# A change to a kernel

A Trainium2 kernel in raw Bass. Each change is traced through the code before it is run; then its result is given, and at the end why.

## The inputs

From the reference program:

~~~python
kernel_name = 'mk_conv_preact_d4_conv_nchw48_r2_64373b'
~~~

The reference program's inputs, by name, type and shape:

~~~text
x: float32 [4, 48, 128, 128]
L0_conv_qkv_w: float32 [144, 48, 1, 1]
L0_conv_dw_w: float32 [144, 1, 3, 3]
L0_conv_proj_w: float32 [48, 48, 1, 1]
L0_conv_temperature: float32 [1, 1, 1]
L1_conv_down_w: float32 [48, 48, 5]
L1_conv_down_b: float32 [48]
L1_conv_right_w: float32 [48, 48, 5]
L1_conv_right_b: float32 [48]
L1_conv_left_w: float32 [48, 48, 5]
L1_conv_left_b: float32 [48]
L2_conv_down_w: float32 [48, 48, 5]
L2_conv_down_b: float32 [48]
L2_conv_right_w: float32 [48, 48, 5]
L2_conv_right_b: float32 [48]
L2_conv_left_w: float32 [48, 48, 5]
L2_conv_left_b: float32 [48]
L3_conv_W1: float32 [48, 16]
L3_conv_b1: float32 [16]
L3_conv_gamma: float32 [8]
L3_conv_beta: float32 [8]
L3_conv_dw_w: float32 [8, 1, 3, 3]
L3_conv_dw_b: float32 [8]
L3_conv_pw_w: float32 [8, 8, 1, 1]
L3_conv_pw_b: float32 [8]
L3_conv_W2: float32 [8, 48]
L3_conv_b2: float32 [48]
~~~

## The kernel

This version passes the check below. Parts that the changes do not touch are left out, as marked.

~~~python
from contextlib import ExitStack
import concourse.bass as bass
from concourse import mybir
ALU = mybir.AluOpType
ACT = mybir.ActivationFunctionType
AX = mybir.AxisListType.X
F32 = mybir.dt.float32
ds = bass.ds
NB, C, H, W = 4, 48, 128, 128
HALF = 64
P = HALF + C
LO, HI = slice(0, C), slice(HALF, P)
K2, J2 = H // 2, W // 2
SUB = K2 * J2
IMG = 2 * SUB
COLS = NB * IMG
BN = 512
NSTAT = IMG // BN
GN_EPS = 1e-5
NORM_FLOOR_SQ = 1e-24
IN_ROWS = 16
IN_COLS = IN_ROWS * W
LOADS = H // IN_ROWS
BLK = 8
NBLK = K2 // BLK
ZSUB = (BLK + 2) * J2
PAIRS = 4 * NBLK
QK = 2 * C
STEPS = H - 1
PASSES = 4
CHUNK = 2048
NCH = COLS // CHUNK
PER = IMG // CHUNK
VCH = 2
V_COLS = 5120
TOK = 48
HID = 16
G = HID // 2
TCOLS = H * W * C // 128
TPAIRS = TCOLS // (2 * TOK)
GROUPS = TPAIRS // 4
GW = W + 2
WQ = 16
NQ = W // WQ
LN_EPS = 1e-5
TWO = 2
X_STATS = 1 + NB * LOADS
SLOTS = (0, 2, 5, 8, 11, 14)
N_CONST = 11
N_GATE = 6 + 2 * G
N_SCAN_DMA = 2 + 6 * 10
N_BAND = G * 3 * 5
ATT_LINKS = 8
MLP_LINKS = 10
EARLY = 10
class Chain:
    def __init__(self, eng, sem):
        self.eng, self.sem, self.links, self.turn = eng, sem, 0, None
    def enter(self, turn, rate):
        self.turn, self.rate, self.first = turn, rate, self.links
    def leave(self, turns):
        assert self.links == self.first + self.rate, (self.links - self.first, self.rate)
        self.links, self.turn = self.first + turns * self.rate, None
    def link(self, ins):
        ins.then_inc(self.sem, 1)
        self.links += 1
        self.eng.wait_ge(self.sem, self.links if self.turn is None else self.turn * self.rate + self.links)
def build(nc, x, qkv_t, v_w, dw_t, dw_v, proj_t, temp, scan_w, scan_b,
          w1, b1, gamma, beta, gdw, gdw_b, gpw_t, gpw_b, w2, b2,
          ident_c, group_half_c, group_flat_c, saved, flat, out):
    with ExitStack() as ctx:
        def sb(name, shape):
            return ctx.enter_context(nc.sbuf_tensor(name, shape, F32))
        def sem(name):
            return ctx.enter_context(nc.semaphore(name))
        image = sb("image", [128, COLS])
        identp = sb("identp", [128, 130])
        group_half = sb("group_half", [P, P])
# ... lines 79 to 92 left out
        work = sb("work", [128, 13300])
        ident = identp[:, 1:129]
        image5 = image[0:P, :].rearrange("p (b s k j) -> p b s k j", b=NB, s=2, k=K2)
        def cut(at, dims, parts=128):
            n = 1
            for m in dims:
                n *= m
            v = work[0:parts, at:at + n]
            if len(dims) == 2:
                v = v.rearrange("p (a b) -> p a b", a=dims[0])
            elif len(dims) == 3:
                v = v.rearrange("p (a b c) -> p a b c", a=dims[0], b=dims[1])
            return v
        rows_in = [band[0:P, :, :].rearrange("p a b -> p (a b)")[:, 0:IN_COLS], cut(13300 - IN_COLS, [IN_COLS], P)]
        blk_z = [cut(i * 2 * ZSUB, [2 * ZSUB], P) for i in range(2)]
        blk_n = [cut((2 + i) * 2 * ZSUB, [2 * ZSUB], P) for i in range(2)]
        at = 8 * ZSUB
        qkv_sb = cut(at, [3 * C], P)
        at += 3 * C
        qk_w = [cut(at + i * 6 * QK, [3, 2, QK], P) for i in range(2)]
        at += 12 * QK
        v_taps = cut(at, [9, P], C)
        at += 9 * P
        out_w = [cut(at + i * 3 * P, [3, P], P) for i in range(2)]
        at += 6 * P
        dw_sb = cut(at, [9, 3 * C], P)
        at += 27 * C
        gram = cut(at, [QK], QK)
        gram_d = cut(at + QK, [QK], QK)
        at += 2 * QK
        v_sb, proj_sb, logits, probs, probs_n, mix_t = (cut(at + i * C, [C], C) for i in range(6))
        ones = cut(at + 6 * C, [C], QK)
        at += 7 * C
        dwv_sb, temp_sb, col = cut(at, [9], C), cut(at + 9, [1], C), cut(at + 10, [8], QK)
# ... lines 127 to 132 left out
        back = [cut(i * CHUNK, [CHUNK], P) for i in range(PER)]
# ... lines 134 to 139 left out
        at = 1024
# ... lines 141 to 160 left out
        bank = [ctx.enter_context(nc.psum_tensor(f"bank{i}", [128, 512], F32)) for i in range(8)]
# ... lines 162 to 166 left out
        s_back_gap = sem("s_back_gap")
# ... lines 168 to 171 left out
        s_zero = sem("s_zero")
        s_border = sem("s_border")
        s_load = [sem(f"s_load{i}") for i in range(2)]
        s_split = sem("s_split")
        s_stat = sem("s_stat")
        s_dve = sem("s_dve")
        s_gn_v = sem("s_gn_v")
        s_gn_mm = sem("s_gn_mm")
        s_gn_std = sem("s_gn_std")
        s_gn = sem("s_gn")
        s_wts = sem("s_wts")
        s_stage = sem("s_stage")
        s_qk = sem("s_qk")
        s_qk_sb = sem("s_qk_sb")
        s_gram = sem("s_gram")
        s_sm_v = sem("s_sm_v")
        s_sm_a = sem("s_sm_a")
        s_sm_t = sem("s_sm_t")
        s_outw = sem("s_outw")
        s_conv = sem("s_conv")
        s_x1 = sem("s_x1")
        s_save = [sem(f"s_save{b}") for b in range(NB)]
        s_scan_w = sem("s_scan_w")
        s_scan_c = sem("s_scan_c")
        s_prod = [sem(f"s_prod{g}") for g in range(2)]
        s_state = [sem(f"s_state{g}") for g in range(2)]
# ... lines 198 to 228 left out
        def own_wait(eng, semaphore, value):
            value = eng.compute_val(value)
            eng.wait_ge(s_gap, 2)
            eng.wait_ge(semaphore, value)
        SCANS = [(True, False, 0, False), (False, False, 0, True), (True, True, 1, False), (False, True, 2, False)]
        def line(g, along_w, at):
            b = slice(2 * g, 2 * g + 2)
            return image5[:, b, at % 2, :, at // 2] if along_w else image5[:, b, at % 2, at // 2, :]
        def step_at(forward, n):
            return (n, n + 1) if forward else (STEPS - n, STEPS - 1 - n)
        def natural(eng, bp, q, m, a, half):
            src, lanes = (LO, HI)[half], (LO, HI)[a]
            o = nat[m % 2][lanes, :].rearrange("p (k s j q) -> p s k j q", k=BLK, s=2, j=J2)
            i0 = image5[src, ds(2 * bp + a, 1), :, ds(q * PER * BLK + m * BLK, BLK), :]
            i1 = back[m][src, a * 2 * BN:(a + 1) * 2 * BN]
            return eng.tensor_tensor(o[:, :, :, :, half], i0.rearrange("p b s k j -> p (b s) k j"),
                                     i1.rearrange("p (s k j) -> p s k j", s=2, k=BLK), ALU.add)
        def hidden_views(i):
            return (hid[:, i * 512:(i + 1) * 512].rearrange("p (g t c) -> p t g c", g=4, t=4),
                    bank[2 + i][:, :].rearrange("p (t g c) -> p t g c", t=4, g=4))
        TAPS = [(LO, 0, 0, 1), (LO, 1, 0, 0), (HI, 0, 0, 2), (HI, 1, 0, 1), (LO, 1, 1, 2), (HI, 0, 1, 0)]
        def conv_rows(sub):
            return [(0, 1, -1), (1, 0, 0), (2, 1, 0)] if sub == 0 else [(0, 0, 0), (1, 1, 0), (2, 0, 1)]
        @block.sync
        def _(sp):
            rows = x.rearrange("b c h w -> b c (h w)")
            sp.wait_ge(s_gap, 2)
            with sp.Fori(0, NB) as b:
                with sp.Fori(0, LOADS // 2) as q:
                    for m in range(2):
                        sp.wait_ge(s_split, b * LOADS + q * 2 + m + 1)
                        src = rows[ds(b, 1), :, ds(q * 2 * IN_COLS + m * IN_COLS, IN_COLS)]
                        sp.dma_start(rows_in[m][LO, :], src.rearrange("b c n -> (b c) n")).then_inc(s_load[m], 16)
                        src = rows[ds(b, 1), :, ds(q * 2 * IN_COLS + m * IN_COLS + 1, IN_COLS - 1)]
                        sp.dma_start(rows_in[m][HI, 0:IN_COLS - 1],
# ... lines 264 to 292 left out
            for i in range(2):
                sp.wait_ge(s_x1, TWO + (NB - 1) * 2 * NBLK + (i + 1) * NBLK)
                for half, rows in enumerate((LO, HI)):
                    dst, src = (v.rearrange("p (s n) -> p s n", s=2)[:, :, i * SUB // 2:(i + 1) * SUB // 2]
                                for v in (saved[0][half, :, (NB - 1) * IMG:], image[rows, (NB - 1) * IMG:]))
                    sp.dma_start(dst, src).then_inc(s_save[NB - 1], 16)
            for b in range(NB):
                sp.wait_ge(s_save[b], 64 if b == NB - 1 else 32)
            sp.wait_ge(s_back_gap, PER)
            def bring(c):
                for half, rows in enumerate((LO, HI)):
                    sp.dma_start(back[c % PER][rows, :],
                                 saved[0][half, :, c * CHUNK:(c + 1) * CHUNK]).then_inc(s_back[c % PER], 16)
            def save_columns(b, c0, c1):
                for half, rows in enumerate((LO, HI)):
                    sp.dma_start(saved[1][half, :, b * IMG + c0:b * IMG + c1],
                                 image[rows, b * IMG + c0:b * IMG + c1]).then_inc(s_save[b], 16)
            for c in range(PER):
                bring(c)
# ... lines 312 to 323 left out
            for b in range(NB):
                sp.wait_ge(s_save[b], 128 if b == NB - 1 else 64)
            with sp.Fori(0, NB // 2) as bp:
                with sp.Fori(0, NBLK // PER) as q:
                    for m in range(PER):
                        sp.wait_ge(s_res, bp * NBLK + PER * q + (m + 1))
                        sp.wait_ge(s_res_p, bp * NBLK + PER * q + (m + 1))
                        for half, rows in enumerate((LO, HI)):
                            kept_rows = saved[1][half].rearrange("p (b s n) -> p b s n", b=NB, s=2)
                            src = kept_rows[:, ds(2 * bp, 2), :, ds(q * PER * BN + m * BN, BN)]
                            sp.dma_start(back[m][rows, :].rearrange("p (a n) -> p a n", a=4),
                                         src.rearrange("p b s n -> p (b s) n")).then_inc(s_back[m], 16)
            for b in range(NB):
                for m in range(2):
# ... lines 338 to 343 left out
            def residual(b):
                sp.wait_ge(s_xn, b + 1)
                sp.dma_start(toks[:, b, :].rearrange("p (c w) -> p c w", c=C), grid[b]).then_inc(s_res3[b % 2], 16)
            residual(0)
            residual(1)
            for b in range(NB):
                if b + 2 < NB:
                    sp.wait_ge(s_b2, b + 1)
                    residual(b + 2)
                sp.wait_ge(s_add, TWO + (b + 1) * 2 * NQ)
                sp.dma_start(grid_out[b], toks[:, b, :].rearrange("p (c w) -> p c w", c=C)).then_inc(s_out, 16)
            sp.wait_ge(s_out, 16 * NB)
        @block.gpsimd
        def _(pool):
            pool_chain = Chain(pool, s_pool)
            def ms(v, value):
                pool_chain.link(nc.gpsimd.memset(v, value))
            for s, n in ((s_split, TWO), (s_qk_sb, TWO), (s_gram, TWO), (s_x1, TWO), (s_res, PER), (s_res_p, PER),
                         (s_conv, 2 * NBLK), (s_qk, 4), (s_swap, 1), (s_add, TWO), (s_flat[0], 32), (s_flat[1], 32)):
                pool.sem_inc(s, n)
            for m in range(2):
                nc.gpsimd.memset(rows_in[m][32:HALF, :], 0.0).then_inc(s_gap, 1)
            pool.wait_ge(s_gap, 2)
            for m in range(2):
                ms(blk_n[m], 0.0)
                nc.gpsimd.memset(blk_z[m], 0.0).then_inc(s_border, 1)
                pool.wait_ge(s_border, m + 1)
            ms(ones, 1.0)
            ms(zero_row, 0.0)
            ms(qk_w[0], 0.0)
            ms(qk_w[1], 0.0)
            ms(v_taps, 0.0)
            ms(out_w[0], 0.0)
            nc.gpsimd.memset(out_w[1], 0.0).then_inc(s_zero, 1)
            pool.wait_ge(s_zero, 1)
            ms(scan_bias[:, :], 0.0)
            nc.gpsimd.memset(scan_wt[:, :, :, :], 0.0).then_inc(s_scan_w, 1)
            pool.wait_ge(s_scan_w, 1)
            pool.wait_ge(s_split, TWO + NB * LOADS)
            pool.wait_ge(s_const, 16 * N_CONST)
            pool.wait_ge(s_gate_w, 16 * N_GATE)
            n = 0
            for c in range(G):
                for dx in range(3):
                    for dy in range(3):
                        tap = gdw_sb[:, c * 9 + dy * 3 + dx:c * 9 + dy * 3 + dx + 1]
                        if dy:
                            pool.wait_ge(s_band, n)
                            ins = nc.gpsimd.tensor_scalar(band_tmp[dy - 1], identp[:, dy:dy + 128], tap, None, ALU.mult)
                            ins.then_inc(s_band, 1)
                            pool.wait_ge(s_band, n + 1)
                            nc.gpsimd.tensor_tensor(band[:, c * 3 + dx, :], band[:, c * 3 + dx, :], band_tmp[dy - 1],
                                                    ALU.add).then_inc(s_band, 1)
                            n += 2
                        else:
                            nc.gpsimd.tensor_scalar(band[:, c * 3 + dx, :], identp[:, 0:128], tap, None,
                                                    ALU.mult).then_inc(s_band, 1)
                            n += 1
            assert n == N_BAND
            for g in range(2):
                pool.wait_ge(s_state[g], 1)
            pool.wait_ge(s_band, N_BAND)
            for m in range(PER):
                nc.gpsimd.memset(back[m][32:HALF, :], 0.0).then_inc(s_back_gap, 1)
            pool.wait_ge(s_back_gap, PER)
            pool.wait_ge(s_swap, 6 * K2 + 1)
            for g in range(2):
                pool.wait_ge(s_state[g], PASSES * STEPS + 1)
            with pool.Fori(0, NB) as b:
                for m in range(VCH, PER):
                    pool.wait_ge(s_back[m], b * 32 + 32)
                    dst = image[0:P, ds(b * IMG + m * CHUNK, CHUNK)]
                    nc.gpsimd.tensor_tensor(dst, dst, back[m], ALU.add).then_inc(s_kept_p, 1)
            pool.wait_ge(s_swap, 2 * 6 * K2 + 1)
            for g in range(2):
                pool.wait_ge(s_state[g], 2 * (PASSES * STEPS + 1))
            with pool.Fori(0, NB // 2) as bp:
                with pool.Fori(0, NBLK // PER) as q:
                    for m in range(PER):
                        pool.wait_ge(s_back[m], bp * (NBLK * 8) + q * 32 + (32 * NB + 32))
                        pool.wait_ge(s_flat[m % 2], bp * (NBLK * 16) + q * 64 + (m // 2 * 32 + 32))
                        natural(nc.gpsimd, bp, q, m, 1, 1).then_inc(s_res_p, 1)
            pool.wait_ge(s_flat[0], 32 + 32 * NCH // 2)
            pool.wait_ge(s_flat[1], 32 + 32 * NCH // 2)
            ms(w1_sb, 0.0)
            ms(n_pad, 0.0)
            for m in range(2):
                nc.gpsimd.memset(x_t[m][96:128, :], 1.0).then_inc(s_gate_zero, 1)
            pool.wait_ge(s_gate_zero, 2)
            pool.dma_start(w1_sb[0:TOK, 0:HID], w1).then_inc(s_gate_const, 16)
# ... lines 434 to 436 left out
            pool.wait_ge(s_band, N_BAND)
            nc.gpsimd.tensor_copy(s1[:, 0:WQ], ident[:, 0:WQ]).then_inc(s_band, 1)
            n = N_BAND + 1
            for c in range(1, G):
# ... lines 441 to 457 left out
        def _(act):
# ... lines 459 to 464 left out
            for dst, src in consts:
                act.dma_start(dst, src).then_inc(s_const, 16)
            def split(c):
                m, b, k0 = c % 2, c // LOADS, c % LOADS * BLK
                act.wait_ge(s_load[m], 32 * (c // 2 + 1))
                src = rows_in[m].rearrange("p (k s j q) -> p s k j q", k=BLK, s=2, j=J2)[:, :, :, :, 0]
                nc.scalar.copy(image5[:, b, :, k0:k0 + BLK, :], src).then_inc(s_split, 1)
            for c in range(LOADS):
                split(c)
            def deviation(r, c0=0, c1=NB):
                act.wait_ge(s_gn_v, 3 * r + 3)
                nc.scalar.activation(gn_std[:, c0:c1], gn_var[:, c0:c1], ACT.Sqrt).then_inc(s_gn_std, 1)
            deviation(0, 0, 1)
            def stage(b, n, m):
                for sub in range(2):
                    kk0, rows = 1 - sub, BLK + 1
                    top = isinstance(n, int) and n == 0 and sub == 1
                    bottom = isinstance(n, int) and n == NBLK - 1 and sub == 0
                    if top or bottom:
                        o = sub * ZSUB + (0 if top else BLK + 1) * J2
                        nc.scalar.copy(blk_z[m][:, o:o + J2], zero_row)
                        nc.scalar.copy(blk_n[m][:, o:o + J2], zero_row)
                        rows = BLK
                        kk0 += top
                    for buf, part, d, e in ((blk_z, slice(0, P), (0, J2), (0, J2)),
                                            (blk_n, LO, (0, J2 - 1), (1, J2)), (blk_n, HI, (1, J2), (0, J2 - 1))):
                        dst = buf[m][part, sub * ZSUB + kk0 * J2:sub * ZSUB + (kk0 + rows) * J2]
                        src = image5[part, ds(b, 1), sub, ds(n * BLK - 1 + kk0, rows), e[0]:e[1]]
                        last = nc.scalar.activation(dst.rearrange("p (k j) -> p k j", j=J2)[:, :, d[0]:d[1]],
                                                    src.rearrange("p b k j -> p (b k) j"), ACT.Identity,
                                                    bias=gn_shift[part, ds(b, 1)], scale=gn_scale[part, ds(b, 1)])
                last.then_inc(s_stage, 1)
            def norms(b):
                act.wait_ge(s_sm_v, 5 * b + 1)
                nc.scalar.activation(col[:, 2:3], col[:, 1:2], ACT.Sqrt).then_inc(s_sm_a, 1)
            def exponentials(b):
                act.wait_ge(s_sm_v, 5 * b + 3)
                nc.scalar.activation(probs, logits, ACT.Exp, bias=col[0:C, 5:6],
                                     accum_out=col[0:C, 6:7]).then_inc(s_sm_a, 1)
# ... lines 504 to 513 left out
            with act.Fori(0, NB - 1) as b:
                for n in range(2):
                    own_wait(act, s_conv, b * 2 * NBLK + (2 * NBLK - 2 + 2 * n))
                    own_wait(act, s_qk, b * PAIRS + (PAIRS + 4 * n))
                    stage(b + 1, n, n)
                norms(b)
                own_wait(act, s_qk, b * PAIRS + (PAIRS + 8))
                stage(b + 1, 2, 0)
                exponentials(b)
                own_wait(act, s_qk, b * PAIRS + (PAIRS + 12))
                stage(b + 1, 3, 1)
                with act.Fori(2, NBLK // 2 - 1) as h:
                    for u in range(2):
                        own_wait(act, s_qk, b * PAIRS + 8 * h + (PAIRS + 4 * u))
                        stage(b + 1, 2 * h + u, u)
                for n in range(NBLK - 2, NBLK):
                    own_wait(act, s_qk, b * PAIRS + (PAIRS + 4 * n))
                    stage(b + 1, n, n % 2)
                for n in range(2):
                    own_wait(act, s_qk, b * PAIRS + (2 * PAIRS + 4 * n))
                    stage(b, n, n)
                with act.Fori(1, NBLK // 2 - 1) as h:
                    for u in range(2):
                        own_wait(act, s_conv, b * 2 * NBLK + 4 * h + (2 * NBLK + 2 * u - 2))
                        stage(b, 2 * h + u, u)
                for n in range(NBLK - 2, NBLK):
                    own_wait(act, s_conv, b * 2 * NBLK + (2 * NBLK + 2 * n - 2))
                    stage(b, n, n % 2)
            def normalise(layer, b, c0, c1):
                act.wait_ge(s_gn, 2 * layer + 3 + b // 2)
                act.wait_ge(s_save[b], (layer + 1) * (64 if b == NB - 1 else 32))
                v = image[0:P, b * IMG + c0:b * IMG + c1]
                return nc.scalar.activation(v, v, ACT.Identity, bias=gn_shift[0:P, b:b + 1],
                                            scale=gn_scale[0:P, b:b + 1])
            norms(NB - 1)
            exponentials(NB - 1)
            for n in range(NBLK):
                act.wait_ge(s_conv, (NB - 1 if n < 2 else NB) * 2 * NBLK + 2 * n - 2)
                stage(NB - 1, n, n % 2)
                if n == 1:
                    deviation(2, 0, 2)
                elif n < 6 and n:
                    last = normalise(0, n // 2 - 1, n % 2 * SUB, (n % 2 + 1) * SUB)
            last.then_inc(s_state[0], 1)
            def exchange(along_w, i, n):
                def part(rows, s):
                    v = image5[rows, :, s, :, ds(i, 1)] if along_w else image5[rows, :, s, ds(i, 1), :]
                    return v.rearrange("p b k j -> p b (k j)")
                own_wait(act, s_swap, n + 1)
                nc.scalar.copy(swap_tmp[HI], part(LO, 1)).then_inc(s_swap, 1)
                own_wait(act, s_swap, n + 2)
                nc.scalar.copy(part(LO, 1), part(HI, 0)).then_inc(s_swap, 1)
                own_wait(act, s_swap, n + 3)
                nc.scalar.copy(part(HI, 0), swap_tmp[HI]).then_inc(s_swap, 1)
            for layer in range(2):
                if layer:
                    deviation(2 * layer + 2, 0, 2)
                    for b in range(2):
                        last = normalise(layer, b, 0, IMG)
                    last.then_inc(s_state[0], 1)
                deviation(2 * layer + 3, 2, NB)
                normalise(layer, NB - 1, V_COLS, IMG).then_inc(s_tail, 1)
# ... lines 576 to 583 left out
                for g in range(2):
                    act.wait_ge(s_state[g], layer * (PASSES * STEPS + 1) + 1 + 2 * STEPS)
                exchange(False, 0, n0 + 3 * (K2 - 2))
                exchange(False, K2 - 1, n0 + 3 * (K2 - 1))
# ... lines 588 to 593 left out
                for g in range(2):
                    act.wait_ge(s_state[g], (layer + 1) * (PASSES * STEPS + 1))
                exchange(True, 0, n0 + 3 * (K2 - 1))
            rows = flat.rearrange("b (c n) -> b c n", c=C)
            with act.Fori(0, NB // 2) as bp:
                with act.Fori(0, NBLK // PER) as q:
                    for m in range(PER):
                        act.wait_ge(s_res, bp * NBLK + PER * q + (PER + m + 1))
                        act.wait_ge(s_res_p, bp * NBLK + PER * q + (PER + m + 1))
                        for i, part in enumerate((LO, HI)):
                            dst = rows[ds(2 * bp + i, 1), :, ds(q * PER * CHUNK + m * CHUNK, CHUNK)]
                            act.dma_start(dst.rearrange("b c n -> (b c) n"), nat[m % 2][part, :]).then_inc(s_flat[m % 2], 16)
            deviation(6)
            def take_tokens(b, g):
                act.wait_ge(s_xt_p, b * GROUPS + (g + 1))
                nc.scalar.copy(x_t[0][0:96, :], bank[0][0:96, :]).then_inc(s_xt_a, 1)
            def gelu_twice(b):
                for i in range(4):
                    act.wait_ge(s_hid, b * GROUPS + 4 * (i + 1))
                    nc.scalar.activation(hid_t[:, i * 512:(i + 1) * 512], bank[2 + i][:, :], ACT.Gelu).then_inc(s_gelu, 1)
                act.wait_ge(s_gelu, b * 5 + 4)
                nc.scalar.activation(hid_t, hid_t, ACT.Gelu).then_inc(s_gelu, 1)
            def take_turned(b, first, dst):
                for i in range(2):
                    act.wait_ge(s_gt_p, b * 8 + (first + i))
                    nc.scalar.copy(dst[:, i * 512:(i + 1) * 512], bank[i][:, :]).then_inc(s_gt_a, 1)
            def mlp(b, more):
                for i in range(2):
# ... lines 622 to 644 left out
            mlp(NB - 1, False)
        @block.tensor
        def _(pe):
            mm = nc.tensor.matmul
            def group_sums(r, parts, groups, c0=0, c1=NB):
                pe.wait_ge(s_gn_v, 3 * r + 1)
                mm(bank_gn[0:parts, c0:c1], groups, mean_var[0:parts, c0:c1, 0], start=True, stop=True).then_inc(s_gn_mm, 1)
                pe.wait_ge(s_gn_v, 3 * r + 2)
                mm(bank_gn[0:parts, NB + c0:NB + c1], groups, gn_sq[0:parts, c0:c1], start=True, stop=True).then_inc(s_gn_mm, 1)
            pe.wait_ge(s_const, 16 * N_CONST)
            group_sums(0, P, group_half[:, :], 0, 1)
            pe.wait_ge(s_wts, 1)
            def query_keys(stages, pairs, slots, gram_free):
                def conv_pair(i):
                    n, sub, kp = i // 4, (i // 2) % 2, 2 * (i % 2)
                    if i % 4 == 0:
                        pe.wait_ge(s_stage, stages + (n + 1))
                    pe.wait_ge(s_qk_sb, pairs + (i + 1))
                    for c in range(2):
                        dst = bank[i % 2][:, c * 2 * QK:(c + 1) * 2 * QK]
                        prods = [(buf, dy, s, dk) for buf in range(2) for dy, s, dk in conv_rows(sub)]
                        for t, (buf, dy, s, dk) in enumerate(prods):
                            o = s * ZSUB + (1 + 2 * (kp + c) + dk) * J2
                            last = mm(dst, (blk_z, blk_n)[buf][n % 2][:, o:o + 2 * J2],
                                      qk_w[buf][:, dy].rearrange("p a b -> p (a b)"),
                                      start=(t == 0), stop=(t == len(prods) - 1))
                    last.then_inc(s_qk, 1)
                def gram_pair(i):
                    pe.wait_ge(s_qk_sb, pairs + (i + 1 + TWO))
                    if i == 0:
                        gram_free()
                    for c in range(4):
                        v = qk_sb[i % 2][:, c * QK:(c + 1) * QK]
                        last = mm(bank_gram[0:QK, 0:QK], v, v, start=(i == 0 and c == 0),
                                  stop=(i == PAIRS - 1 and c == 3))
                    last.then_inc(s_gram, 1)
                for i in range(PAIRS + 1):
                    if i < PAIRS:
                        conv_pair(i)
                    if i:
                        gram_pair(i - 1)
                    if i in slots:
                        slots[i]()
            def key_norms(b):
                own_wait(pe, s_sm_v, 5 * b + 2)
                mm(bank_small[0:C, 0:C], ones, gram_d[:, C:QK], start=True, stop=True).then_inc(s_sm_t, 1)
            def mixing(b):
                own_wait(pe, s_sm_v, 5 * b + 4)
                mm(bank_small[0:C, 64:64 + C], probs_n, proj_sb, start=True, stop=True).then_inc(s_sm_t, 1)
            def tap_weights(b):
                pe.wait_ge(s_sm_v, 5 * b + 5)
                for t in range(9):
                    last = mm(bank_wt[0:P, t * C:(t + 1) * C], v_taps[:, t, :], mix_t, start=True, stop=True)
                last.then_inc(s_sm_t, 1)
            def output_conv(b, stages, behind_first=None):
                pe.wait_ge(s_outw, b + 1)
                for n in range(NBLK):
                    pe.wait_ge(s_stage, stages + (n + 1))
                    for sub in range(2):
                        pe.wait_ge(s_x1, b * 2 * NBLK + (2 * n + sub + 1))
                        prods = [(buf, dy, s, dk) for buf in range(2) for dy, s, dk in conv_rows(sub)]
                        for t, (buf, dy, s, dk) in enumerate(prods):
                            o = s * ZSUB + (1 + dk) * J2
                            last = mm(bank_out[sub][0:P, :], out_w[buf][:, dy, :],
                                      (blk_z, blk_n)[buf][n % 2][:, o:o + BLK * J2],
                                      start=(t == 0), stop=(t == len(prods) - 1))
                        last.then_inc(s_conv, 1)
                    if n == 0 and behind_first:
                        behind_first()
            query_keys(0, 0, {PAIRS - 2: lambda: group_sums(1, P, group_half[:, :], 1, NB)}, lambda: None)
            with pe.Fori(0, NB - 1) as b:
                query_keys(b * 2 * NBLK + NBLK, b * PAIRS + PAIRS,
                           {SLOTS[2] - 1: lambda: key_norms(b), SLOTS[4] - 1: lambda: mixing(b),
                            SLOTS[5] - 1: lambda: tap_weights(b)},
                           lambda: pe.wait_ge(s_sm_v, 5 * b + 1))
                output_conv(b, b * 2 * NBLK + 2 * NBLK)
            key_norms(NB - 1)
            mixing(NB - 1)
            tap_weights(NB - 1)
            output_conv(NB - 1, (2 * NB - 1) * NBLK, lambda: group_sums(2, P, group_half[:, :], 0, 2))
            def step(layer, done, scan, n):
                forward, along_w, kind, _ = SCANS[scan]
                at, _ = step_at(forward, n)
                wt = scan_wt[:, 3 * layer + kind]
                for g in range(2):
                    pe.wait_ge(s_state[g], done + (layer * (PASSES * STEPS + 1) + 1))
                    src = line(g, along_w, at)
                    dst = bank[g][0:P, 0:2 * J2].rearrange("p (b j) -> p b j", b=2)
                    mm(dst, wt[:, 1], src, start=True, stop=False)
                    mm(dst[:, :, 1:J2], wt[:, 0], src[:, :, 0:J2 - 1], start=False, stop=False)
                    mm(dst[:, :, 0:J2 - 1], wt[:, 2], src[:, :, 1:J2], start=False, stop=True).then_inc(s_prod[g], 1)
            for layer in range(2):
                if layer:
# ... lines 738 to 750 left out
                def turn_tokens(g):
                    if g >= 2:
                        pe.wait_ge((s_xt_a, s_xt_v)[g % 2], b * (GROUPS // 2) + g // 2)
                    for t in range(4):
                        o = (4 * g + t) * 2 * TOK
                        last = nc.tensor.transpose(bank[g % 2][0:2 * TOK, t * 128:(t + 1) * 128],
                                                   xn[:, o:o + 2 * TOK], ident)
                    last.then_inc(s_xt_p, 1)
                def hidden(g):
                    pe.wait_ge((s_xt_a, s_xt_v)[g % 2], b * (GROUPS // 2) + (g // 2 + 1))
                    if after and g % 8 == 0:
                        pe.wait_ge((s_hid_a, s_hid_v)[g // 8], b * 2)
                    lanes = slice(g % 4 * 2 * HID, (g % 4 + 1) * 2 * HID)
                    last = mm(bank[2 + g // 4][lanes, :], w1_sb, x_t[g % 2][0:97, :], start=True, stop=True)
                    last.then_inc(s_hid, 1)
# ... lines 766 to 770 left out
            def mlp(b, more):
# ... lines 772 to 781 left out
                for q in range(NQ):
                    last = nc.tensor.transpose(bank[q // 4][:, q % 4 * 128:(q % 4 + 1) * 128],
                                               spm[:, q * 128:(q + 1) * 128], ident)
                    if q % 4 == 3:
                        last.then_inc(s_gt_p, 1)
                pe.wait_ge(s_add, b * 2 * NQ + TWO)
                pe.wait_ge(s_ln_a, b * 2 + 2)
                for c in range(G):
# ... lines 790 to 825 left out
        def _(dve):
# ... lines 827 to 829 left out
            stat6 = stats[:, :].rearrange("p (b n) -> p b n", b=NB)
            def take_stats(parts, b, c, src):
                dst = stat6[0:parts, ds(b, 1), ds(c * 6, 6)].rearrange("p b n -> p (b n)")
                return v.bn_stats(dst, src)
            def group_norm(r, parts, n_stat, c0=0, c1=NB):
                p, c = slice(0, parts), slice(c0, c1)
                for b in range(c0, c1):
                    last = v.bn_aggr(mean_var[p, b, :], stat6[p, b, 0:6 * n_stat])
                last.then_inc(s_gn_v, 1)
                dve.wait_ge(s_gn_mm, 2 * r + 1)
                link(v.tensor_copy(gn_mean[p, c], bank_gn[p, c]))
                link(v.tensor_tensor(gn_off[p, c], mean_var[p, c, 0], gn_mean[p, c], ALU.subtract))
                link(v.tensor_tensor(gn_sq[p, c], gn_off[p, c], gn_off[p, c], ALU.mult))
                v.tensor_tensor(gn_sq[p, c], gn_sq[p, c], mean_var[p, c, 1], ALU.add).then_inc(s_gn_v, 1)
                dve.wait_ge(s_gn_mm, 2 * r + 2)
                v.tensor_scalar(gn_var[p, c], bank_gn[p, NB + c0:NB + c1], GN_EPS, None, ALU.add).then_inc(s_gn_v, 1)
                dve.wait_ge(s_gn_std, r + 1)
                link(v.reciprocal(gn_scale[p, c], gn_std[p, c]))
                v.scalar_tensor_tensor(out=gn_shift[p, c], in0=gn_mean[p, c], scalar=-1.0, in1=gn_scale[p, c],
                                       op0=ALU.mult, op1=ALU.mult).then_inc(s_gn, 1)
                dve.wait_ge(s_gn, r + 1)
            v.memset(gn_std[:, :], 1.0)
            v.memset(gn_var[:, :], 1.0).then_inc(s_stat, 1)
            dve.wait_ge(s_const, 16 * N_CONST)
            dve.wait_ge(s_zero, 1)
            for rows, pos, buf, dx in TAPS:
                for dy in range(3):
                    v.tensor_tensor(qk_w[buf][rows, dy, pos, :], qkv_sb[rows, 0:QK], dw_sb[rows, dy * 3 + dx, 0:QK],
                                    ALU.mult)
            for t in range(9):
                for cols in (LO, HI):
                    last = v.tensor_scalar(v_taps[:, t, cols], v_sb, dwv_sb[:, t:t + 1], None, ALU.mult)
            last.then_inc(s_wts, 1)
            def x_stats(c):
                dve.wait_ge(s_split, c + 1 + TWO)
                for s in range(2):
                    at = c // LOADS * IMG + s * SUB + c % LOADS * BN
                    last = take_stats(P, c // LOADS, c % LOADS * 2 + s, image[0:P, at:at + BN])
                last.then_inc(s_stat, 1)
            for c in range(LOADS):
                x_stats(c)
            dve.wait_ge(s_stat, 1 + LOADS)
            group_norm(0, P, NSTAT, 0, 1)
            def take_pair(pairs, i):
                dve.wait_ge(s_qk, pairs + (i + 1 + 4))
                dve.wait_ge(s_gram, pairs + (i + 1))
                v.tensor_copy(qk_sb[i % 2], bank[i % 2][:, 0:4 * QK]).then_inc(s_qk_sb, 1)
            def softmax_step(b, t):
                if t == 0:
                    dve.wait_ge(s_gram, b * PAIRS + (PAIRS + TWO))
                    link(v.tensor_copy(gram, bank_gram[0:QK, 0:QK]))
                    link(v.tensor_tensor(gram_d, gram, ident[0:QK, 0:QK], ALU.mult))
                    link(v.tensor_reduce(col[:, 0:1], gram_d, AX, ALU.add))
                    v.tensor_scalar(col[:, 1:2], col[:, 0:1], NORM_FLOOR_SQ, None, ALU.max).then_inc(s_sm_v, 1)
                elif t == 1:
                    dve.wait_ge(s_sm_a, 2 * b + 1)
                    link(v.reciprocal(col[:, 3:4], col[:, 2:3]))
                    v.tensor_scalar(gram_d, ident[0:QK, 0:QK], col[:, 3:4], None, ALU.mult).then_inc(s_sm_v, 1)
                elif t == 2:
                    dve.wait_ge(s_sm_t, 3 * b + 1)
                    link(v.scalar_tensor_tensor(out=logits, in0=gram[0:C, C:QK], scalar=col[0:C, 3:4],
                                                in1=bank_small[0:C, 0:C], op0=ALU.mult, op1=ALU.mult))
                    link(v.tensor_scalar(logits, logits, temp_sb, None, ALU.mult))
                    link(v.tensor_reduce(col[0:C, 4:5], logits, AX, ALU.max))
                    v.tensor_scalar(col[0:C, 5:6], col[0:C, 4:5], -1.0, None, ALU.mult).then_inc(s_sm_v, 1)
                elif t == 3:
                    dve.wait_ge(s_sm_a, 2 * b + 2)
                    link(v.reciprocal(col[0:C, 7:8], col[0:C, 6:7]))
                    v.tensor_scalar(probs_n, probs, col[0:C, 7:8], None, ALU.mult).then_inc(s_sm_v, 1)
                elif t == 4:
                    dve.wait_ge(s_sm_t, 3 * b + 2)
                    v.tensor_copy(mix_t, bank_small[0:C, 64:64 + C]).then_inc(s_sm_v, 1)
                else:
                    dve.wait_ge(s_sm_t, 3 * b + 3)
                    taps = bank_wt[:, 0:9 * C].rearrange("p (y x c) -> p y x c", y=3, x=3)
                    for rows, pos, buf, dx in TAPS:
                        last = v.tensor_copy(out_w[buf][rows, :, (LO, HI)[pos]], taps[rows, :, dx, :])
                    last.then_inc(s_outw, 1)
            def add_block(b, n, staged):
                for sub in range(2):
                    dve.wait_ge(s_conv, b * 2 * NBLK + 2 * n + (2 * NBLK + sub + 1))
                    if staged is not None:
                        dve.wait_ge(s_stage, staged)
                    dst = image5[:, ds(b, 1), sub, ds(n * BLK, BLK), :].rearrange("p b k j -> p (b k j)")
                    v.tensor_tensor(dst, dst, bank_out[sub][0:P, :], ALU.add).then_inc(s_x1, 1)
                    dve.wait_ge(s_x1, b * 2 * NBLK + 2 * n + (sub + 1 + TWO))
                    last = take_stats(P, b, 2 * n + sub, dst)
                return last
            for i in range(PAIRS):
                take_pair(0, i)
                if 1 <= i <= (NB - 1) * LOADS:
                    x_stats(LOADS + i - 1)
                if i == PAIRS - 3:
                    dve.wait_ge(s_stat, X_STATS)
                    group_norm(1, P, NSTAT, 1, NB)
            with dve.Fori(0, NB - 1) as b:
                chain.enter(b, ATT_LINKS)
                for i in range(PAIRS):
                    take_pair(b * PAIRS + PAIRS, i)
                    if i in SLOTS:
                        softmax_step(b, SLOTS.index(i))
                with dve.Fori(0, NBLK - 1) as n:
                    add_block(b, n, b * 2 * NBLK + n + (2 * NBLK + 2))
                add_block(b, NBLK - 1, None).then_inc(s_stat, 1)
                chain.leave(NB - 1)
            for t in range(len(SLOTS)):
                softmax_step(NB - 1, t)
            dve.wait_ge(s_stat, X_STATS + 2)
            group_norm(2, P, NSTAT, 0, 2)
            for n in range(NBLK):
                last = add_block(NB - 1, n, (2 * NB - 1) * NBLK + n + 2 if n < NBLK - 1 else None)
            last.then_inc(s_stat, 1)
            def step(layer, done, scan, n):
                forward, along_w, kind, ahead = SCANS[scan]
                _, at = step_at(forward, n)
                src = (at - 1) % H if ahead else at
                for g in range(2):
                    dve.wait_ge(s_prod[g], done + (layer * PASSES * STEPS + 1))
                    prod = bank[g][0:P, 0:2 * J2].rearrange("p (b j) -> p b j", b=2)
                    v.scalar_tensor_tensor(out=line(g, along_w, at), in0=prod,
                                           scalar=scan_bias[:, 3 * layer + kind:3 * layer + kind + 1],
                                           in1=line(g, along_w, src), op0=ALU.add, op1=ALU.add).then_inc(s_state[g], 1)
            for layer in range(2):
                if layer:
                    for pair in range(2):
                        with dve.Fori(2 * pair, 2 * pair + 2) as b:
                            for m in range(VCH):
                                dve.wait_ge(s_back[m], b * 32 + 32)
                                dst = image[0:P, ds(b * IMG + m * CHUNK, CHUNK)]
                                v.tensor_tensor(dst, dst, back[m], ALU.add).then_inc(s_kept_v, 1)
                            for m in range(PER):
                                if m < VCH:
# ... lines 962 to 964 left out
                                for c in range(4):
                                    last = take_stats(P, b, m * 4 + c, image[0:P, ds(b * IMG + (m * CHUNK + c * BN), BN)])
                            last.then_inc(s_stat, 1)
                        if pair == 0:
                            dve.wait_ge(s_stat, X_STATS + NB + 2)
                            group_norm(4, P, NSTAT, 0, 2)
                dve.wait_ge(s_stat, X_STATS + (1 + layer) * NB)
                group_norm(2 * layer + 3, P, NSTAT, 2, NB)
                for b, n in ((2, IMG), (3, V_COLS)):
                    dve.wait_ge(s_save[b], (layer + 1) * (64 if b == NB - 1 else 32))
                    cols = image[0:P, b * IMG:b * IMG + n]
                    last = v.tensor_scalar(cols, cols, gn_scale[0:P, b:b + 1], gn_shift[0:P, b:b + 1],
                                           ALU.mult, ALU.add)
                last.then_inc(s_state[1], 1)
                dve.wait_ge(s_scan_c, 16 * N_SCAN_DMA)
                for scan in range(PASSES):
# ... lines 981 to 983 left out
                for g in range(2):
                    dve.wait_ge(s_state[g], (layer + 1) * (PASSES * STEPS + 1))
            with dve.Fori(0, NB // 2) as bp:
                with dve.Fori(0, NBLK // PER) as q:
# ... lines 988 to 993 left out
            for b in range(NB):
                dve.wait_ge(s_tok[b], 16)
                for c in range(TCOLS // BN):
                    last = take_stats(128, b, c, toks[:, b, c * BN:(c + 1) * BN])
            last.then_inc(s_stat, 1)
            dve.wait_ge(s_stat, X_STATS + 2 * NB + 1)
            group_norm(6, 128, TCOLS // BN)
            per_w = [128, W, G]
# ... lines 1002 to 1007 left out
            def affine(b):
                v.tensor_scalar(xn, toks[:, ds(b, 1), :].rearrange("p b n -> p (b n)"), gn_scale[:, ds(b, 1)],
                                gn_shift[:, ds(b, 1)], ALU.mult, ALU.add).then_inc(s_xn, 1)
            def take_tokens(b, g):
                dve.wait_ge(s_xt_p, b * GROUPS + (g + 1))
                v.tensor_copy(x_t[1][0:96, :], bank[1][0:96, :]).then_inc(s_xt_v, 1)
# ... lines 1014 to 1086 left out
def kernel(**inputs):
# ... lines 1088 to 1117 left out
    aps = {k: nc.dram_tensor(f"in_{k}", t.shape, F32, kind="ExternalInput").ap() for k, t in arrays.items()}
    saved = [nc.dram_tensor(f"saved{i}", (2, C, COLS), F32).ap() for i in range(2)]
    flat = nc.dram_tensor("flat_rows", (NB, C * H * W), F32).ap()
    out = nc.dram_tensor("out_0", (NB, C, H, W), F32, kind="ExternalOutput").ap()
# ... lines 1122 to 1125 left out
~~~

## The check

Each version is built for the chip and then run in the instruction-level simulator with its race detector on. The run must end, and the outputs must be finite and agree with the reference within bounds. A version can fail by a data race, a semaphore race, a deadlock, NaN or inf, wrong values, a read of memory that it has not written, or a refusal by the build. The simulator fills memory that was never written with NaN and refuses most reads of bytes that still belong to an earlier tile. The race detector takes semaphore waits and drains, with what follows from them, as order. Queue order serves between TensorE's matmuls and transposes, except in the row-tile case below; on another engine it does not order a compute instruction's write after an earlier compute instruction's read, whatever the distance. It also counts as data races, when nothing orders them, two engines on one PSUM bank and 32-partition quadrant, reads included; two matmuls from different row tiles of one tiling mode into one bank and quadrant; and two Pool instructions in which different Q7 cores both read or both write the same 16 partitions, the cores being counted from each operand's start partition. A wait on an engine's compute instruction covers its earlier compute instructions. Most reads of SBUF or PSUM bytes last written under another tensor's name are refused, padding included.

## Change 1, to the kernel above

~~~diff
--- before.py
+++ after.py
@@ -106,11 +106,14 @@
         rows_in = [band[0:P, :, :].rearrange("p a b -> p (a b)")[:, 0:IN_COLS], cut(13300 - IN_COLS, [IN_COLS], P)]
         blk_z = [cut(i * 2 * ZSUB, [2 * ZSUB], P) for i in range(2)]
         blk_n = [cut((2 + i) * 2 * ZSUB, [2 * ZSUB], P) for i in range(2)]
+        blk_2 = [r.rearrange("p (e s n) -> p e s n", e=2, s=2) for r in rows_in]
         at = 8 * ZSUB
         qkv_sb = cut(at, [3 * C], P)
         at += 3 * C
         qk_w = [cut(at + i * 6 * QK, [3, 2, QK], P) for i in range(2)]
         at += 12 * QK
+        qk_w2 = cut(at, [2, QK], P)
+        at += 2 * QK
         v_taps = cut(at, [9, P], C)
         at += 9 * P
         out_w = [cut(at + i * 3 * P, [3, P], P) for i in range(2)]
@@ -181,6 +184,7 @@
         s_gn = sem("s_gn")
         s_wts = sem("s_wts")
         s_stage = sem("s_stage")
+        s_pack = sem("s_pack")
         s_qk = sem("s_qk")
         s_qk_sb = sem("s_qk_sb")
         s_gram = sem("s_gram")
@@ -372,6 +376,7 @@
             ms(zero_row, 0.0)
             ms(qk_w[0], 0.0)
             ms(qk_w[1], 0.0)
+            ms(qk_w2, 0.0)
             ms(v_taps, 0.0)
             ms(out_w[0], 0.0)
             nc.gpsimd.memset(out_w[1], 0.0).then_inc(s_zero, 1)
@@ -379,7 +384,11 @@
             ms(scan_bias[:, :], 0.0)
             nc.gpsimd.memset(scan_wt[:, :, :, :], 0.0).then_inc(s_scan_w, 1)
             pool.wait_ge(s_scan_w, 1)
-            pool.wait_ge(s_split, TWO + NB * LOADS)
+            for g in range(2):
+                pool.wait_ge(s_state[g], 1)
+            for m in range(PER):
+                nc.gpsimd.memset(back[m][32:HALF, :], 0.0).then_inc(s_back_gap, 1)
+            pool.wait_ge(s_back_gap, PER)
             pool.wait_ge(s_const, 16 * N_CONST)
             pool.wait_ge(s_gate_w, 16 * N_GATE)
             n = 0
@@ -400,12 +409,7 @@
                                                     ALU.mult).then_inc(s_band, 1)
                             n += 1
             assert n == N_BAND
-            for g in range(2):
-                pool.wait_ge(s_state[g], 1)
             pool.wait_ge(s_band, N_BAND)
-            for m in range(PER):
-                nc.gpsimd.memset(back[m][32:HALF, :], 0.0).then_inc(s_back_gap, 1)
-            pool.wait_ge(s_back_gap, PER)
             pool.wait_ge(s_swap, 6 * K2 + 1)
             for g in range(2):
                 pool.wait_ge(s_state[g], PASSES * STEPS + 1)
@@ -545,12 +549,13 @@
                 v = image[0:P, b * IMG + c0:b * IMG + c1]
                 return nc.scalar.activation(v, v, ACT.Identity, bias=gn_shift[0:P, b:b + 1],
                                             scale=gn_scale[0:P, b:b + 1])
-            norms(NB - 1)
-            exponentials(NB - 1)
             for n in range(NBLK):
                 act.wait_ge(s_conv, (NB - 1 if n < 2 else NB) * 2 * NBLK + 2 * n - 2)
                 stage(NB - 1, n, n % 2)
-                if n == 1:
+                if n == 0:
+                    norms(NB - 1)
+                    exponentials(NB - 1)
+                elif n == 1:
                     deviation(2, 0, 2)
                 elif n < 6 and n:
                     last = normalise(0, n // 2 - 1, n % 2 * SUB, (n % 2 + 1) * SUB)
@@ -654,20 +659,27 @@
             pe.wait_ge(s_const, 16 * N_CONST)
             group_sums(0, P, group_half[:, :], 0, 1)
             pe.wait_ge(s_wts, 1)
-            def query_keys(stages, pairs, slots, gram_free):
+            def query_keys(stages, pairs, slots, gram_free, packed):
                 def conv_pair(i):
                     n, sub, kp = i // 4, (i // 2) % 2, 2 * (i % 2)
                     if i % 4 == 0:
                         pe.wait_ge(s_stage, stages + (n + 1))
+                        if packed is not None:
+                            pe.wait_ge(s_pack, packed + (n + 1))
                     pe.wait_ge(s_qk_sb, pairs + (i + 1))
                     for c in range(2):
                         dst = bank[i % 2][:, c * 2 * QK:(c + 1) * 2 * QK]
-                        prods = [(buf, dy, s, dk) for buf in range(2) for dy, s, dk in conv_rows(sub)]
+                        prods = [(buf, dy, s, dk) for buf in range(2) for dy, s, dk in conv_rows(sub)
+                                 if packed is None or buf == 0 or dy == 2]
                         for t, (buf, dy, s, dk) in enumerate(prods):
                             o = s * ZSUB + (1 + 2 * (kp + c) + dk) * J2
                             last = mm(dst, (blk_z, blk_n)[buf][n % 2][:, o:o + 2 * J2],
                                       qk_w[buf][:, dy].rearrange("p a b -> p (a b)"),
-                                      start=(t == 0), stop=(t == len(prods) - 1))
+                                      start=(t == 0), stop=(packed is None and t == len(prods) - 1))
+                        for side in range(0 if packed is None else 2):
+                            o = (kp + c) * 2 * J2
+                            last = mm(dst[:, side * QK:(side + 1) * QK], blk_2[n % 2][:, side, sub, o:o + 2 * J2],
+                                      qk_w2[:, side, :], start=False, stop=(side == 1))
                     last.then_inc(s_qk, 1)
                 def gram_pair(i):
                     pe.wait_ge(s_qk_sb, pairs + (i + 1 + TWO))
@@ -711,12 +723,13 @@
                         last.then_inc(s_conv, 1)
                     if n == 0 and behind_first:
                         behind_first()
-            query_keys(0, 0, {PAIRS - 2: lambda: group_sums(1, P, group_half[:, :], 1, NB)}, lambda: None)
+            query_keys(0, 0, {PAIRS - 2: lambda: group_sums(1, P, group_half[:, :], 1, NB)}, lambda: None, None)
             with pe.Fori(0, NB - 1) as b:
                 query_keys(b * 2 * NBLK + NBLK, b * PAIRS + PAIRS,
                            {SLOTS[2] - 1: lambda: key_norms(b), SLOTS[4] - 1: lambda: mixing(b),
                             SLOTS[5] - 1: lambda: tap_weights(b)},
-                           lambda: pe.wait_ge(s_sm_v, 5 * b + 1))
+                           lambda: pe.wait_ge(s_sm_v, 5 * b + 1),
+                           b * NBLK)
                 output_conv(b, b * 2 * NBLK + 2 * NBLK)
             key_norms(NB - 1)
             mixing(NB - 1)
@@ -856,6 +869,9 @@
                 for dy in range(3):
                     v.tensor_tensor(qk_w[buf][rows, dy, pos, :], qkv_sb[rows, 0:QK], dw_sb[rows, dy * 3 + dx, 0:QK],
                                     ALU.mult)
+            for side, dx in ((0, 0), (1, 2)):
+                for dy, rows in enumerate((LO, HI)):
+                    v.tensor_tensor(qk_w2[rows, side, :], qkv_sb[rows, 0:QK], dw_sb[rows, dy * 3 + dx, 0:QK], ALU.mult)
             for t in range(9):
                 for cols in (LO, HI):
                     last = v.tensor_scalar(v_taps[:, t, cols], v_sb, dwv_sb[:, t:t + 1], None, ALU.mult)
@@ -905,7 +921,15 @@
                     for rows, pos, buf, dx in TAPS:
                         last = v.tensor_copy(out_w[buf][rows, :, (LO, HI)[pos]], taps[rows, :, dx, :])
                     last.then_inc(s_outw, 1)
-            def add_block(b, n, staged):
+            def pack(stages, n):
+                dve.wait_ge(s_stage, stages + (n + 1))
+                for side, src in ((0, HI), (1, LO)):
+                    rows = blk_n[n % 2][src, :].rearrange("p (s n) -> p s n", s=2)
+                    v.tensor_copy(blk_2[n % 2][HI, side], rows[:, :, J2:(BLK + 1) * J2])
+                    v.tensor_copy(blk_2[n % 2][LO, side, 0], rows[:, 1, 0:BLK * J2])
+                    last = v.tensor_copy(blk_2[n % 2][LO, side, 1], rows[:, 0, J2:(BLK + 1) * J2])
+                last.then_inc(s_pack, 1)
+            def add_block(b, n, staged, between=None):
                 for sub in range(2):
                     dve.wait_ge(s_conv, b * 2 * NBLK + 2 * n + (2 * NBLK + sub + 1))
                     if staged is not None:
@@ -914,6 +938,8 @@
                     v.tensor_tensor(dst, dst, bank_out[sub][0:P, :], ALU.add).then_inc(s_x1, 1)
                     dve.wait_ge(s_x1, b * 2 * NBLK + 2 * n + (sub + 1 + TWO))
                     last = take_stats(P, b, 2 * n + sub, dst)
+                    if between and sub == 0:
+                        between()
                 return last
             for i in range(PAIRS):
                 take_pair(0, i)
@@ -922,15 +948,18 @@
                 if i == PAIRS - 3:
                     dve.wait_ge(s_stat, X_STATS)
                     group_norm(1, P, NSTAT, 1, NB)
+            pack(NBLK, 0)
             with dve.Fori(0, NB - 1) as b:
                 chain.enter(b, ATT_LINKS)
                 for i in range(PAIRS):
                     take_pair(b * PAIRS + PAIRS, i)
+                    if i % 4 == 2 and i // 4 < NBLK - 1:
+                        pack(b * 2 * NBLK + NBLK, i // 4 + 1)
                     if i in SLOTS:
                         softmax_step(b, SLOTS.index(i))
                 with dve.Fori(0, NBLK - 1) as n:
                     add_block(b, n, b * 2 * NBLK + n + (2 * NBLK + 2))
-                add_block(b, NBLK - 1, None).then_inc(s_stat, 1)
+                add_block(b, NBLK - 1, None, lambda: pack(b * 2 * NBLK + 3 * NBLK, 0)).then_inc(s_stat, 1)
                 chain.leave(NB - 1)
             for t in range(len(SLOTS)):
                 softmax_step(NB - 1, t)
~~~

### Trace

1. The diff, in order.
   - `blk_2` views `rows_in` as `[P, 2, 2, 512]`.
   - `qk_w2` takes 192 columns of `work`; later cuts move up by 192.
   - Semaphore `s_pack` is new.
   - Pool: `qk_w2` memset added. The `s_split` wait goes, the `s_state` waits and `back` gap memsets move ahead of the band work.
   - ACT tail: `norms(NB - 1)` and `exponentials(NB - 1)` move from before `stage(NB - 1, 0, 0)` to after it.
   - PE: `query_keys` gains a packed path with two matmuls from `blk_2` and `qk_w2`, and a wait on `s_pack`.
   - DVE: `qk_w2` products, `pack`, the `between` hook, and pack calls.

2. Space. ZSUB = 640, so `at` starts at 5120: 5264 after `qkv_sb`, 6416 after `qk_w`, 6608 after `qk_w2`, 7616 after `v_taps`, 8288 after `out_w`, 9584 after `dw_sb`, 9776 after the grams, 10112 after the small ones, 10130 after `col`. `rows_in[1]` starts at 11252. The cuts on lines 127 to 132 are left out, so the exact sum is open; 1122 columns remain for them.

3. Packed arithmetic. `conv_rows(0)` has dy 0 at s=1, dk=-1 and dy 1 at s=0, dk=0; `conv_rows(1)` has dy 0 at s=0, dk=0 and dy 1 at s=1.
   - `pack` puts `rows[:, 1, 0:512]` in LO for sub 0, `rows[:, 0, 64:576]` in LO for sub 1, and both s from 64:576 in HI. Those are the dy 0 and dy 1 rows.
   - Side 0 reads HI of `blk_n` with dx 0 into position 0; side 1 reads LO with dx 2 into position 1. TAPS says `(HI, 0, 1, 0)` and `(LO, 1, 1, 2)`: agreement.
   - The remaining buf 1 product is dy == 2. For kp+c = 3, `o` = 384 and the slice ends at 512, inside the view. The values are right.

4. Unwritten bytes? PE reads all 112 partitions of `blk_2`. LO and HI are written by `pack`; partitions 48 to 63 hold zeros from `memset(rows_in[m][32:HALF, :], 0.0)`, which the loads do not touch. `qk_w2` is zeroed before `s_zero`, on which DVE waits before multiplying. Names are unchanged, since the views lie in `band` and `work`.

5. Matmul legality. `blk_2` gives [112, 128] stationary, `qk_w2` [112, 96] moving, with output in the same bank. By the Trainium skill's PSUM page, a matmul without `first_mm` adds where the written bit is set; the `start=True` product covered all 192 columns of `dst`, so both side matmuls add. The next `c` clears bits, not data, and chunk 0 is complete by then.

6. Does `pack` overwrite input rows still in use? `x_stats` reaches c = 31 at i = 24 and waits on all 32 splits, before `pack(NBLK, 0)`. Each split waits on its loads, so this closes. Within a pass, pack n writes slot n%2 after `take_pair` i = 4(n-1)+2, whose `s_qk` wait covers pair 4(n-2)+3, the last reader of that slot.

7. `s_pack` counts. The first pack gives 1. Pass b=0 adds n=1..7 at i = 2, 6, ..., 26, giving 8; its tail gives 9. PE at b=1, n=0 waits for 8+1 = 9. Pass b=2 waits from 17 to 24, and its tail pack gives 25 with no PE reader. Counts agree.

8. Can the tail pack hang? At b=2 it needs `s_stage` at 32+24+1 = 57. ACT has 8 + 3*16 = 56 stages after its loop, so number 57 is `stage(3, 0, 0)`. With `norms(3)` in front, ACT would wait for `s_sm_v` 16, which DVE gives only after this pack; the move removes that cycle. At b=0 the pack needs stage 25, which needs `s_conv` 30, image 0's n=6, already complete when sub 0 of n=7 is. No hang.

9. What did the moved `norms` order? Its wait `act.wait_ge(s_sm_v, 5 * b + 1)` at b=3 is 16, incremented in `softmax_step(3, 0)`, which DVE reaches after `add_block(2, 7)`, which waited for every output convolution of image 2. It thus also protected `blk_z[0]` and `blk_n[0]` from the next stage. Does the stage's own wait replace it?

   The pool starts `s_conv` at 16. PE reads slot 0 for image 2, n=6, in `output_conv`; its two increments bring the semaphore to 16+32+14 = 62. The stage at n=0 waits for `(NB - 1) * 2 * NBLK + 2 * n - 2` = 48-2 = 46. That is image 1, n=6, sixteen too low.

   ACT's preceding wait, for `stage(2, 7, 1)`, is 32+(16+14-2) = 60: image 2, n=5. Nothing between that and `stage(3, 0, 0)` waits. The increment to 61 and 62, hence the reads of slot 0 at n=6, is unordered with the writes of `stage(3, 0, 0)` to `blk_z[0]` and `blk_n[0]`.

10. Could another wait cover it? `own_wait` adds only `s_gap` 2. The tail's `s_stage` goes from ACT outward and orders PE after ACT, not the reverse. PE needs `s_stage` 55 for n=6, already met before stage 57 begins, and its sub 0 and sub 1 need `s_x1` from DVE, so PE can easily still be reading. ACT's write can even precede the n=6 matmuls, which would then use image 3's rows. Stage n=1 is covered, since `norms(3)` now stands before it; n=2 waits for 66, correct.

11. Pool move. Both `s_state` counts at 1 imply image 3's convolutions and all stages are complete through DVE's statistics, so band writes come after the last reader of `blk_2`. `back` stops at 8192. Whether `band_tmp` stays clear of `back` now that loads can start earlier rests on lines left out.

12. Weighing: the packed path is sound in values, counts and bytes. The lost ordering in step 9 is present on every schedule for a detector that follows semaphore order: ACT writes slot 0 with no wait on PE's n=6 reads. It comes before any comparison of outputs, so a data race is the forecast, with wrong values only as its consequence.

Verdict before the run: it fails with a data race (chance of passing: 5 in 100).

### Result

The version failed with a data race.

~~~text
RaceCondition: Single-core race (core 0)
WRITE(work) without proper synchronization with prior op READ(work) which is PE instruction #2351, but this WRITE is only synchronized with PE instructions through #2349.
Prior Instruction I-3868 :  PE Matmult out=[dt.float32@bank5_set:[[512, 112], [1, 512]]] in=[dt.float32@work_set+64:[[13300, 112], [1, 512]], dt.float32@work_set+7728:[[13300, 112], [1, 112]]] start_tensor_calc=False stop_tensor_calc=False tile_size=(128, 128) tile_position=(0, 0) 
Current Instruction I-1817 : ACT Activation wait:S[s_conv]>=46 out=[dt.float32@work_set+64:[[13300, 112], [1, 576]]] in=[dt.float32@image_set+24576:[[32768, 112], [1, 576]], dt.float32@gn_shift_set+3:[[4, 112], [1, 1]], dt.float32@gn_scale_set+3:[[4, 112], [1, 1]], 0] func=ActivationFunctionType.Identity 
~~~

## Trying a fix

Step 9 found this. The message's ACT write at `work` column 64 waits for `s_conv` 46; PE matmult #2351 reads that column as `blk_z[0]`, with `out_w[0]` dy 1 at 7728. The wait must be 62, in place of the order that `norms(NB - 1)` used to give.

~~~diff
--- before.py
+++ after.py
@@ -551,5 +551,5 @@
                                             scale=gn_scale[0:P, b:b + 1])
             for n in range(NBLK):
-                act.wait_ge(s_conv, (NB - 1 if n < 2 else NB) * 2 * NBLK + 2 * n - 2)
+                act.wait_ge(s_conv, NB * 2 * NBLK + 2 * n - 2)
                 stage(NB - 1, n, n % 2)
                 if n == 0:
~~~

The tail stages now wait for 62, 64, 66 and onward, each the count after the slot's last output convolution. The tail pack needs stage 57, which needs only `s_conv` 62; DVE has already waited for 63 there, so no cycle forms. The loop's own waits already use the right counts. Left over are the layout on left-out lines, the moved Pool work and values not yet compared, a modest risk. Chance of passing: 87 in 100.

The patched version passed the check.

The pass confirms that 62 orders `stage(NB - 1, 0, 0)` behind its slot's last reader, without a hang; the patched version was not run on a chip. The patch cures the fault. At n = 1 the rise from 48 to 64 adds no order, since `norms(NB - 1)` already covers it. Only the overlap of stage 0 with unfinished reads is given up. A wait for 62 at n = 0 alone would also serve.

## Why change 1 failed

The deciding rule is the check's: only semaphore waits and drains, with what follows from them, order two engines. In the passing kernel the low threshold did no harm, because the `s_sm_v` wait in `norms(NB - 1)` stood first and followed DVE's `add_block` over all of image 2. A chip could be harmed too: the Trainium skill's overview says engines run in parallel unless a semaphore stands between them.

The trace in hindsight. Step 9 decided it, with the moved `norms` named as the lost order. Steps 8 and 10 support it; 57, 56, 30 and 55 all recount correctly. The pass of the patched version settles, for the simulator, the space sum left open in step 2 and the `back` and `band_tmp` doubt of step 11, both of which rested on left-out lines. It also agrees with the packed values of step 3, the counts of step 7 and the absence of a hang in step 8.

To carry over. When a call that contains a wait is moved past a buffer write, list every earlier access to that buffer that its wait covered, directly or through other engines. Then recompute whether the waits that still stand before the write, its own or an earlier one, reach the last of those accesses.
